# A change to a kernel

A Trainium2 kernel in raw Bass. Each change is traced through the code before it is run; then its result is given, and at the end why.

## The inputs

From the reference program:

~~~python
kernel_name = 'mk_vit_tower_d1_tok_img768_9ef5e4'
~~~

The reference program's inputs, by name, type and shape:

~~~text
x: float32 [4, 3, 224, 224]
L0_tok_p1_kqv_w: float32 [192, 27]
L0_tok_p1_kqv_b: float32 [192]
L0_tok_p1_proj_w: float32 [64, 64]
L0_tok_p1_proj_b: float32 [64]
L0_tok_p1_n1_g: float32 [27]
L0_tok_p1_n1_b: float32 [27]
L0_tok_p1_n2_g: float32 [64]
L0_tok_p1_n2_b: float32 [64]
L0_tok_p1_m1_w: float32 [64, 64]
L0_tok_p1_m1_b: float32 [64]
L0_tok_p1_m2_w: float32 [64, 64]
L0_tok_p1_m2_b: float32 [64]
L0_tok_p1_w: float32 [32, 64]
L0_tok_p2_kqv_w: float32 [192, 576]
L0_tok_p2_kqv_b: float32 [192]
L0_tok_p2_proj_w: float32 [64, 64]
L0_tok_p2_proj_b: float32 [64]
L0_tok_p2_n1_g: float32 [576]
L0_tok_p2_n1_b: float32 [576]
L0_tok_p2_n2_g: float32 [64]
L0_tok_p2_n2_b: float32 [64]
L0_tok_p2_m1_w: float32 [64, 64]
L0_tok_p2_m1_b: float32 [64]
L0_tok_p2_m2_w: float32 [64, 64]
L0_tok_p2_m2_b: float32 [64]
L0_tok_p2_w: float32 [32, 64]
L0_tok_proj_w: float32 [768, 576]
L0_tok_proj_b: float32 [768]
L0_attn_A: float32 [768, 16]
L0_attn_W_B: float32 [768, 16]
L0_attn_b_B: float32 [16]
L0_attn_W_C: float32 [768, 16]
L0_attn_b_C: float32 [16]
L0_attn_W_D: float32 [768, 1]
L0_attn_b_D: float32 [1]
L0_attn_p_Delta: float32 [768]
L0_ffn_enc_w: float32 [768, 64]
L0_ffn_enc_b: float32 [64]
L0_ffn_sw_w: float32 [64, 8]
L0_ffn_sw_b: float32 [8]
L0_ffn_w1: float32 [8, 768, 64]
L0_ffn_b1: float32 [8, 64]
L0_ffn_w2: float32 [8, 64, 768]
L0_ffn_b2: float32 [8, 768]
~~~

## The kernel

This version passes the check below. Parts that the changes do not touch are left out, as marked.

~~~python
from contextlib import ExitStack
import numpy as np
import concourse.bass as bass
from concourse import mybir
F32 = mybir.dt.float32
BF16 = mybir.dt.bfloat16
ALU = mybir.AluOpType
ACT = mybir.ActivationFunctionType
B = 4
IMG = 224
G = 4
F1 = 27
E = 64
M = 32
XP = IMG + 2
XROWS = XP + 1
T = 448
CH = 112
NCH = T // CH
U = 4
# ... lines 21 to 34 left out
def after(eng, s, count):
    if count > 0:
        eng.wait_ge(s, count)
# ... lines 38 to 41 left out
        def sb(name, shape):
            return ctx.enter_context(nc.sbuf_tensor(name, shape, F32))
        ps = ctx.enter_context(nc.psum_tensor("ps1", [128, 8, 512], F32))
        def bank(k, n=T, rows=128):
            return ps[0:rows, k, 0:n]
# ... lines 47 to 54 left out
        half = (slice(0, 64), slice(64, 128))
# ... lines 56 to 99 left out
        sq = sb("sq", [128, 2, T])
# ... lines 101 to 110 left out
        rs2 = sb("rs2", [128, 2, 2, T])
# ... lines 112 to 126 left out
        s_sq = sem("p1_squared")
        s_var = sem("p1_variance")
        s_ln = sem("p1_log_variance")
        s_rs = sem("p1_inverse_deviation")
# ... lines 131 to 149 left out
        s_dr = sem("p1_denominator_inverse")
# ... lines 151 to 164 left out
        s_z = sem("p1_zero_set")
# ... lines 166 to 434 left out
            def spread(a):
                return a.unsqueeze(1).to_broadcast([128, 2, 64])
# ... lines 437 to 548 left out
BP = BU // 2
NP = NU // 2
RV = BP + 6
# ... lines 552 to 556 left out
        first = BP * (b + 1) + 2 + 2 * (j // 2 if b == B - 1 else j)
# ... lines 558 to 560 left out
def performer2(nc, sem, w, c, t1, t2):
    with ExitStack() as ctx:
        def sb(name, shape):
            return ctx.enter_context(nc.sbuf_tensor(name, shape, F32))
        ps = ctx.enter_context(nc.psum_tensor("ps2", [128, 8, 512], F32))
        def bank(k, n=T, rows=128):
            return ps[0:rows, k, 0:n]
        half = (slice(0, 64), slice(64, 128))
# ... lines 569 to 615 left out
        rows = sb("rows", [128, 129])
# ... lines 617 to 642 left out
        rs2 = sb("rs22", [128, 2, 2, T])
# ... lines 644 to 654 left out
        s_set = sem("p2_buffers_set")
# ... lines 656 to 664 left out
        s_ms = sem("p2_mean_squared")
        s_va = sem("p2_variance")
        s_lv = sem("p2_log_variance")
        s_rs = sem("p2_inverse_deviation")
# ... lines 669 to 671 left out
        s_v = sem("p2_v_product")
# ... lines 673 to 686 left out
        s_dr = sem("p2_denominator_inverse")
# ... lines 688 to 724 left out
            def store(q):
                b, j = divmod(q, J2)
                sp.wait_ge(s_ob, q + 1)
                for i in range(U):
                    dst = bass.AP(t2.tensor, b * (E * T2ROWS * S2) + (1 + (j * U + i) * TR2) * S2,
                                  [[T2ROWS * S2, E], [1, T]])
                    sp.dma_start(dst, ob[half[i % 2], q % 2, i // 2, :]).then_inc(s_t2[q % 2], 16)
# ... lines 732 to 818 left out
            def taps(n, o):
                cols = slice(64 * o, 64 * o + 64)
                for j in range(3):
                    for g in range(2):
                        mm(ps[half[g], o, 0:T], wa[:, j, cols],
                           xt[:, 2 * (n % 3) + g, 0:TR2, j:j + 2 * S2 - 1:2], start=(j == 0), stop=False)
                for g in range(2):
                    mm(ps[half[g], o, 0:T], wc[:, 0, cols], x4[:, 2 * (n % 3) + g, :, 0:2 * S2 - 1:2],
                       start=False, stop=False)
# ... lines 828 to 1015 left out
        def _(dve):
# ... lines 1017 to 1089 left out
            for n in range(LAST):
                u = n % 2
                image = n // BP - 1
                first = n > BP and n % BP == 1 and n <= NP + 1
# ... lines 1094 to 1133 left out
S3 = S2 // 2
L = S3 * S3
TR3 = T // S3
J3 = S3 // TR3
D = 768
DC = D // 128
N = 16
Q = N // 4
NX = 8
NR = 64
MT = NX * NR // 128
STEPS = Q * DC
UNITS = B * J3
RING = 6
GW = T + 4
AR, YB, BS, BX, BF = 4, 4, 5, 6, 7
OWN = ()
FEW = NX + 1
# ... lines 1152 to 1157 left out
def tail(nc, sem, w, c, t2, w1c, xd, dd, bcd, out):
    with ExitStack() as ctx:
        def sb(name, shape, dt=F32):
            return ctx.enter_context(nc.sbuf_tensor(name, shape, dt))
        ps = ctx.enter_context(nc.psum_tensor("ps3", [128, 8, 512], F32))
        def bank(k, n=T, rows=slice(0, 128)):
            return ps[rows, k, 0:n]
        flat = ps[:, :, :].rearrange("p k n -> p (k n)")
        def decay(g):
            at = g // 2 * 1024 + g % 2 * GW
# ... lines 1168 to 1172 left out
        jm = sb("jm768", [128, 128])
        desc = sb("desc", [CH, NCH, NX])
        small = sb("small3", [128, 8])
        eps = small[:, 0:1]
        e8 = small[:, 1:2]
        cap = small[:, 2:3]
        wpa = sb("wpa", [128, 3, D])
        wpb = sb("wpb", [128, 3 * D])
        wma = sb("wma", [128, 3, FEW])
        wmb = sb("wmb", [64, 3, FEW])
# ... lines 1183 to 1190 stand in the diff
        bd = small[:, 6:7]
        aa = sb("aa", [128, 4 * STEPS])
        enc = sb("enc", [128, DC, NR])
        swb = sb("swb", [CH, NCH, NX])
        wv = sb("w1_or_w2", [128, MT * D])
        b1 = sb("b1", [128, MT])
        dg = sb("dg3", [128, 4 * STEPS, 32])
        x3 = sb("x3", [128, TR3 + 1, S2 + 2])
        h = sb("h3", [128, 3, DC, T])
        sq = sb("sq3", [128, 3, T])
        rs1 = sb("rs1", [128, T])
        rs2 = sb("rs2t", [128, T])
        bcs = sb("bcs", [128, T])
        dl = sb("dl", [128, DC, T])
# ... lines 1205 to 1211 left out
        ex = sb("ex", [CH, NCH, NX])
# ... lines 1213 to 1216 left out
        gm = sb("gm", [128, MT, T])
        ot = sb("ot", [CH, 2, D])
        ai, sel32, encb, wm = gm[:, 0, 0:4 * STEPS], gm[:, 1, 0:32], gm[:, 2, 0:CH], gm[:, 3, 0:6]
        few, up = slice(64, 64 + FEW), slice(64, 128)
        wpj = wpb[0:64, :].rearrange("p (j d) -> p j d", d=D)
        sel8 = wpb[few, 0:MT * 128].rearrange("p (m d) -> p m d", d=128)
        b2 = wpb[few, MT * 128:MT * 128 + D]
        rest = MT * 128 + D
        oh8 = wpb[few, rest:rest + T]
        xe = wpb[up, rest + T:rest + 2 * T]
# ... lines 1227 to 1237 stand in the diff
        s_wv = sem("t_expert_weights_loaded")
        s_set = sem("t_buffers_set")
# ... lines 1240 to 1245 left out
        s_pj = sem("t_projected")
        s_hw = sem("t_h_written")
        s_mu = sem("t_token_means_written")
        s_xst = sem("t_h_stored")
        s_dst = sem("t_delta_stored")
        s_bst = sem("t_bc_stored")
        s_xr = [sem("t_x_spread_even"), sem("t_x_spread_odd")]
        s_dr = [sem("t_delta_spread_even"), sem("t_delta_spread_odd")]
# ... lines 1254 to 1268 stand in the diff
        s_ea = sem("t_delta_exponential")
        s_l1 = sem("t_delta_logarithm")
        s_dl = sem("t_delta_written")
        s_a = sem("t_decay_written")
        s_v = sem("t_v_written")
# ... lines 1274 to 1280 left out
        s_cm = sem("t_states_times_c")
# ... lines 1282 to 1288 stand in the diff
        s_gl = sem("t_experts_gelu")
        s_lgp = sem("t_route_logits_product")
        s_r = sem("t_route_steps")
        s_rx = sem("t_route_exponentials")
        s_tr = sem("t_route_turned")
        s_oh = sem("t_route_copied")
        s_mk = sem("t_mask_product")
        s_gm = sem("t_experts_masked")
# ... lines 1297 to 1338 stand in the diff
                    after(sp, s_lb[q], 16 * (i - 1))
# ... lines 1340 to 1360 stand in the diff
            def spread_b(i, q):
                if i < UNITS:
                    sp.wait_ge(s_bst, 32 * (i + 1))
                    after(sp, s_v, STEPS * (i - 1) + STEPS - Q + q + 1)
                    spread_row(bt[:, q, :], i, 0, q).then_inc(s_lb[q], 16)
            def spread_c(i, q):
                if i < UNITS:
                    for own in (True, False):
                        k = max((k for k in range(q, STEPS, Q) if (k in OWN) == own), default=None)
# ... lines 1370 to 1372 left out
                    spread_row(ct[:, q, :], i, 1, q).then_inc(s_lc[q], 16)
# ... lines 1374 to 1380 stand in the diff
            sp.wait_ge(s_w1c, 16)
            load_x(1)
            store_h(0)
            store_bc(0)
# ... lines 1385 to 1416 stand in the diff
                        spread_c(i + 1, 0)
            sp.wait_ge(s_o, 2 * NCH * (UNITS - 1))
            sp.dma_start(w1, w1c).then_inc(s_wv, 16)
            sp.wait_ge(s_hm, MT * UNITS)
            sp.dma_start(w2, w["w2"]).then_inc(s_wv, 16)
        @block.gpsimd
        def _(pool):
# ... lines 1424 to 1443 left out
                   ALU.mult).then_inc(s_cm, 1)
# ... lines 1445 to 1450 stand in the diff
            pool.memset(v[:, :, :, 0:1], 0.0).then_inc(s_set, 1)
# ... lines 1452 to 1462 left out
            for k in range(STEPS - 2, STEPS):
                weigh_out(UNITS - 1, k)
# ... lines 1465 to 1508 stand in the diff
                if q == 0:
                    after(pe, s_hy, DC * i + dc)
                if k in OWN:
                    pe.wait_ge(s_cv, 2 * owned(n))
                else:
                    pe.wait_ge(s_cm, others(n))
                for g in range(4):
                    last = mm(ps[32 * g:32 * g + 32, YB, 0:T], dg[:, 4 * k + g, :], v[:, n % RING, g, 2:T + 2],
                              start=(q == 0), stop=False)
                last.then_inc(s_ns, 1)
# ... lines 1519 to 1552 stand in the diff
                    last.then_inc(s_tr, 1)
                for m in range(MT):
# ... lines 1555 to 1564 stand in the diff
                for o in range(2 * NCH):
                    if P_OUT[o] != k:
                        continue
                    ch, half = divmod(o, 2)
                    cs, lo = slice(ch * CH, ch * CH + CH), half * (D // 2)
                    if o == 0:
                        pe.wait_ge(s_gm, MT * (i + 1))
# ... lines 1572 to 1574 left out
                    into = ps[0:CH, pair_bank(o), :]
# ... lines 1576 to 1608 left out
        def _(act):
            fn = nc.scalar.activation
            def squares(i, ln, chunks):
                for dc in chunks:
                    if ln == 0:
                        act.wait_ge(s_hw, DC * i + dc + 1)
                    else:
                        act.wait_ge(s_hy, DC * i + dc + 1)
                    if dc >= 3:
# ... lines 1618 to 1654 stand in the diff
                n = STEPS * i + k
# ... lines 1656 to 1659 left out
            def start_states(i, k):
# ... lines 1661 to 1666 left out
                fn(v[:, n % RING, :, 1], st[:, 4 * k:4 * k + 4], ACT.Copy,
                   scale=0.0 if i % J3 == 0 else 1.0).then_inc(s_s0, 1)
            def free_pair(n, pair):
                i, k = divmod(n, STEPS)
                if k in OWN:
                    act.wait_ge(s_cv, 2 * owned(n) + pair - 1)
                    at = 4 * k + 2 * pair
                    fn(st[:, at:at + 2], decays(pair)[:, :, T - 1], ACT.Copy).then_inc(s_sv, 1)
                    act.wait_ge(s_sv, 2 * owned(n) + pair - 1)
                else:
                    act.wait_ge(s_sc, 2 * others(n) + pair - 1)
            def add_to_h(i, dc):
                act.wait_ge(s_hs, DC * i + dc + 1)
# ... lines 1680 to 1693 stand in the diff
                b, s = divmod(i, J3)
                if k == A_SQ2[0]:
                    after(act, s_var[0], DC * min(i + 2, UNITS))
                    squares(i, 1, range(0, 3))
# ... lines 1698 to 1714 stand in the diff
                        fn(gm[:, m, :], gm[:, m, :], ACT.Gelu, bias=b1[:, m:m + 1]).then_inc(s_gl, 1)
                    act.preload_act_table_set(BOTH)
                for o in range(2 * NCH):
                    if A_OUT[o] != k:
                        continue
                    ch, half = divmod(o, 2)
                    act.wait_ge(s_o, 2 * NCH * i + o + 1)
                    if half == 0:
                        after(act, s_out[ch % 2], 16 * (2 * i + ch // 2))
                    fn(ot[:, ch % 2, half * (D // 2):(half + 1) * (D // 2)], ps[0:CH, pair_bank(o), 0:D // 2],
                       ACT.Copy).then_inc(s_oa, 1)
                    if half == 1:
# ... lines 1727 to 1758 stand in the diff
        def _(dve):
            tt = nc.vector.tensor_tensor
            ts = nc.vector.tensor_scalar
            cp = nc.vector.tensor_copy
            stt = nc.vector.scalar_tensor_tensor
# ... lines 1764 to 1782 stand in the diff
                        dve.wait_ge(s_l1, 2 * i + half + 1)
                        for dc in range(3 * half, 3 * half + 3):
                            stt(dl[:, dc, :], bank(BF), pd[:, dc:dc + 1], dl[:, dc, :], ALU.add,
                                ALU.max).then_inc(s_dl, 1)
            def weigh(i, k, g):
                n = STEPS * i + k
                if g == 0:
                    dve.wait_ge(s_v, n + 1)
                dve.wait_ge(s_a, 4 * n + g // 2 * 2 + 2)
# ... lines 1792 to 1801 left out
            def own_scan(i, k, pair):
                n = STEPS * i + k
                first = i % J3 == 0
# ... lines 1805 to 1816 left out
            def step(i, k):
                for pair in range(2):
                    weigh(i, k, 2 * pair)
                    weigh(i, k, 2 * pair + 1)
                    if k in OWN:
                        own_scan(i, k, pair)
                    else:
                        scan(i, k, pair)
# ... lines 1825 to 1845 stand in the diff
                    dve.wait_ge(s_r, ROUTE * i + 1)
                    nc.vector.reduce_max(m1[:, :], lg, mybir.AxisListType.X).then_inc(s_r, 1)
                    dve.wait_ge(s_r, ROUTE * i + 2)
                    tt(lg, lg, over(m1[:, :]), ALU.subtract).then_inc(s_r, 1)
                if k == V_EQ:
                    dve.wait_ge(s_r, ROUTE * i + 3)
                    dve.wait_ge(s_rx, i + 1)
                    stt(hit, lg, 0.0, desc[:, :, :], ALU.is_equal, ALU.mult).then_inc(s_r, 1)
# ... lines 1854 to 1867 left out
                for m in range(MT):
# ... lines 1869 to 1871 left out
                    dve.wait_ge(s_mk, MT * i + m + 1)
                    tt(gm[:, m, :], gm[:, m, :], bank(pair_bank(m)), ALU.mult).then_inc(s_gm, 1)
# ... lines 1874 to 1876 left out
            ts(pd[:, :], pd[:, :], bd[:, :], None, ALU.add).then_inc(s_pd, 1)
            dve.wait_ge(s_pd, 2)
            ts(pc[:, :], pd[:, :], -1.0, CAP, ALU.mult, ALU.add).then_inc(s_pd, 1)
# ... lines 1880 to 1886 stand in the diff
            dve.wait_ge(s_pd, 7)
            tt(wpa[:, :, :], wpa[:, :, :], wma[:, :, NX:NX + 1].to_broadcast([128, 3, D]), ALU.subtract).then_inc(s_pd, 1)
            tt(wpj, wpj, wmb[:, :, NX:NX + 1].to_broadcast([64, 3, D]), ALU.subtract).then_inc(s_pd, 1)
            dve.wait_ge(s_pm, 1)
            nc.vector.reduce_sum(pm[:, :], bank(BF, DC), mybir.AxisListType.X).then_inc(s_pd, 1)
            dve.wait_ge(s_pd, 10)
            ts(pbias[:, :], pbias[:, :], pm[:, :], None, ALU.subtract).then_inc(s_pd, 1)
            tt(mub[:, :], pm[:, :], e8[:, :], ALU.mult).then_inc(s_pd, 1)
# ... lines 1895 to 1918 left out
def build(nc, w, c, out):
    t1 = nc.dram_tensor("tokens1", (B, E, T1ROWS, IMG), F32, kind="Internal").ap()
    t2 = nc.dram_tensor("tokens2", (B, E, T2ROWS, S2), F32, kind="Internal").ap()
    w1c = nc.dram_tensor("centred_w1", (128, DC, NX * NR), F32, kind="Internal").ap()
    xd = nc.dram_tensor("h_by_channel", (2, DC, 32, 4, T), F32, kind="Internal").ap()
    dd = nc.dram_tensor("delta_by_channel", (2, DC, 32, 4, T), F32, kind="Internal").ap()
# ... lines 1925 to 1930 left out
        def sem(name):
            sems.append(nc.alloc_semaphore(name))
            return sems[-1]
# ... lines 1934 to 1936 left out
def shape_constants():
# ... lines 1938 to 1966 left out
    c["c64bd"] = np.kron(np.eye(2), c["c64"]).astype(f)
# ... lines 1968 to 1973 stand in the diff
    c["desc"] = np.tile(np.arange(NX, 0, -1, dtype=f), (CH, NCH, 1))
# ... lines 1975 to 1979 left out
def layouts(a):
# ... lines 1981 to 2004 left out
    taps = t["p2_kqv_w"].reshape(192, E, 3, 3)
# ... lines 2006 to 2018 left out
    def chunks(m):
        return m.reshape((-1, 128) + m.shape[1:]).swapaxes(0, 1)
# ... lines 2021 to 2028 stand in the diff
    w["aa"] = s["A"].reshape(DC, 4, 32, Q, 4).transpose(2, 4, 0, 3, 1).reshape(128, 4 * STEPS)
    r = {k[len("L0_ffn_"):]: v for k, v in a.items() if k.startswith("L0_ffn_")}
    w["enc"], w["encb"] = chunks(r["enc_w"]), np.repeat(r["enc_b"][:, None], CH, 1)
    w["sw"], w["swb"] = r["sw_w"], np.tile(r["sw_b"], (CH, NCH, 1))
# ... lines 2033 to 2037 left out
def kernel(**inputs):
# ... lines 2039 to 2043 left out
    for group, into in ((host, w), (shape_constants(), c)):
        for name, a in group.items():
            a = np.ascontiguousarray(a)
            arrays["in_" + name] = a
            into[name] = nc.dram_tensor("in_" + name, a.shape, F32, kind="ExternalInput").ap()
# ... lines 2049 to 2052 left out
~~~

## The check

Each version is built for the chip and then run in the instruction-level simulator with its race detector on. The run must end, and the outputs must be finite and agree with the reference within bounds. A version can fail by a data race, a semaphore race, a deadlock, NaN or inf, wrong values, a read of memory that it has not written, or a refusal by the build. The simulator fills memory that was never written with NaN and refuses most reads of bytes that still belong to an earlier tile.

## Change 1, to the kernel above

~~~diff
--- before.py
+++ after.py
@@ -1183,8 +1183,8 @@
         pbias = sb("pbias", [128, DC])
         pm = small[:, 3:4]
         mub = small[:, 4:5]
-        wbc = sb("wbc", [128, DC, 48])
-        wz = sb("wz", [128, DC, 128])
+        wbc = sb("wbc", [128, DC, 49])
+        pick = sb("pick", [64, 2, 128])
         bbc = small[:, 5:6]
         pd = sb("pd", [128, DC])
         pc = sb("pc", [128, DC])
@@ -1227,11 +1227,12 @@
         sw = wpb[up, rest + 2 * T:rest + 2 * T + NX]
         w1 = wv[:, :].rearrange("p (c m) -> p c m", c=DC)
         w2 = wv[:, :].rearrange("p (m d) -> p m d", d=D)
-        br, cr = slice(0, N), slice(32, 32 + N)
+        br, cr, zr = slice(0, N), slice(32, 32 + N), slice(32, 33 + N)
+        low, mid, top = slice(0, 32), slice(32, 64), slice(96, 128)
         loads = [(ident[:, :], c["ident"]), (jm[:, :], c["jm768"]), (sel32[:, :], c["sel32"]),
                  (sel8, c["sel8"]), (desc[:, :, :], c["desc"]), (eps[:, :], c["eps64"]), (e8[:, :], c["e8"]),
                  (cap[:, :], c["cap"]), (wpa[:, :, :], w["wpa"]), (wpj, w["wpb"]), (pbias[:, :], w["pbias"]),
-                 (wbc[:, :, :], w["wbc"]), (wz[:, :, :], w["wz"]), (bbc[:, :], w["bbc"]), (pd[:, :], w["pd"]),
+                 (wbc[:, :, :], w["wbc"]), (pick[:, :, :], c["pick"]), (bbc[:, :], w["bbc"]), (pd[:, :], w["pd"]),
                  (bd[:, :], w["bd"]), (aa[:, :], w["aa"]), (enc[:, :, :], w["enc"]), (encb[up, :], w["encb"]),
                  (sw, w["sw"]), (swb[:, :, :], w["swb"]), (b1[:, :], w["b1"]), (b2, w["b2"])]
         s_w = sem("t_weights_loaded")
@@ -1254,15 +1255,12 @@
         s_lb = [sem(f"t_b_spread_{q}") for q in range(Q)]
         s_lc = [sem(f"t_c_spread_{q}") for q in range(Q)]
         s_sq = [sem("t_squared_1"), sem("t_squared_2")]
-        s_var = [sem("t_squares_summed_1"), sem("t_squares_summed_2")]
+        s_var = [sem("t_sums_1"), sem("t_sums_2")]
         s_ln = [sem("t_log_variance_1"), sem("t_log_variance_2")]
         s_rs = [sem("t_inverse_deviation_1"), sem("t_inverse_deviation_2")]
-        s_mean = sem("t_mean_2")
         s_ms = sem("t_mean_squared_2")
         s_vr = sem("t_variance_2")
-        s_z = sem("t_z_product")
-        s_zs = sem("t_z_scaled")
-        s_bc = sem("t_bc_product")
+        s_z = sem("t_z_spread")
         s_bn = sem("t_bc_scaled")
         s_bcs = sem("t_bc_written")
         s_mx = sem("t_delta_capped")
@@ -1282,7 +1280,7 @@
         s_ns = sem("t_states_summed")
         s_hs = sem("t_h_added")
         s_hy = sem("t_h_updated")
-        s_en = sem("t_encoded")
+        s_vs = sem("t_variance_spread_2")
         s_xe = sem("t_encoding_written")
         s_hm = sem("t_experts_in_product")
         s_he = sem("t_experts_in_written")
@@ -1297,42 +1295,50 @@
         s_o = sem("t_out_product")
         s_oa = sem("t_out_written")
         s_out = [sem("t_out_stored_even"), sem("t_out_stored_odd")]
-        P_PJ, P_MU, P_VAR, P_Z, P_BC = 1, 7, (8, 10), 11, 9
-        A_HW, A_MU, A_SQ, A_RS, A_MX, A_SP = 5, 11, (9, 13), 14, (16, 17), (17, 18)
-        V_Z, V_BC, V_DL = 15, 14, (18, 19)
-        P_SQ, P_MEAN, P_ENC, P_IN, P_LOG, P_TURN = (0, 2), 1, 4, 5, 6, 10
-        P_MASK, P_OUT = (12, 13, 14, 15), (16, 17, 18, 18, 19, 20, 21, 22)
-        A_SQ2, A_MS, A_RS2, A_EX, A_GL = (2, 4), 5, 7, 11, 14
-        A_OUT = (21, 22, 23, 23, 24, 25, 26, 27)
-        V_VAR, V_ENC, V_IN, V_LOG, V_EQ, V_OH, V_MASK = 6, 8, 9, 10, 12, 14, (16, 17, 18, 19)
-        ROUTE, TAIL = 9, 28
+        P_PJ, P_SUM, P_Z = (1, 3, 4, 5, 7, 8), (9, 11), 14
+        A_HW, A_SQ, A_MU, A_RS = (5, 6.5, 8, 9, 10.5, 12), (9.5, 12.5), 15, 14.5
+        A_MX, A_SP = (17, 17.5), ((18, 18.5), (19, 19.5))
+        V_BC, V_DL = 15, (18, 19)
+        P_SUM2, P_VAR, P_IN, P_LOG, P_TURN = (2, 4), 6, (9, 10, 13, 14), 8, 12
+        P_MASK, P_OUT = (15, 15, 17, 17), (18, 19, 20, 20, 21, 22, 23, 24)
+        A_SQ2, A_MS, A_RS2, A_EX, A_GL = (1, 5.5), 8, 9.5, 12, 17
+        A_OUT = (22, 22.5, 23.5, 24, 25, 26, 27, 28)
+        V_VAR, V_ENC, V_IN, V_LOG, V_EQ, V_OH, V_MASK = 7, 9, (12, 13, 15, 16), 11, 12, 14, (17, 17, 18, 18)
+        ROUTE, TAIL = 9, 29
         def means(i):
             return mu[few, i % 3, :] if i % 3 < 2 else bcs[few, :]
         def pair_bank(o):
             return BX if o % 2 == 0 else BS
+        def tap_bank(dc):
+            return BF if dc in (0, 2, 5) else BS
+        def in_bank(m):
+            return (BX, BF, BX, BS)[m]
+        lg = ps[0:CH, YB, 448:448 + NCH * NX].rearrange("p (h e) -> p h e", e=NX)
+        hit = ps[0:CH, YB, 448 + NCH * NX:448 + 2 * NCH * NX].rearrange("p (h e) -> p h e", e=NX)
         block = ctx.enter_context(nc.Block())
         @block.sync
         def _(sp):
             def load_x(i):
                 b, s = divmod(i, J3)
-                after(sp, s_pj, (DC + 1) * i)
+                after(sp, s_var[0], DC * i)
                 for par in range(2):
                     rows = TR3 + 1 - par
                     src = bass.AP(t2.tensor, b * (E * T2ROWS * S2) + s * (TR3 * 2 * S2) + par * S2,
                                   [[T2ROWS * S2, E], [2 * S2, rows], [1, S2]])
                     sp.dma_start(x3[64 * par:64 * par + 64, 0:rows, 1:S2 + 1], src).then_inc(s_x, 16)
-            def store(src, dst, i, s_st_, s_read):
+            def store(src, dst, i, s_st_, s_read, first, count):
                 for par in range(2):
                     after(sp, s_read[par], 16 * (DC // 2) * (i - 1))
                 for g in range(4):
-                    to = bass.AP(dst.tensor, (i % 2) * (D * T) + g * T, [[4 * T, 32], [128 * T, DC], [1, T]])
-                    sp.dma_start(to, src[32 * g:32 * g + 32]).then_inc(s_st_, 16)
+                    to = bass.AP(dst.tensor, (i % 2) * (D * T) + first * (128 * T) + g * T,
+                                 [[4 * T, 32], [128 * T, count], [1, T]])
+                    sp.dma_start(to, src[32 * g:32 * g + 32, first:first + count, :]).then_inc(s_st_, 16)
             def store_h(i):
                 sp.wait_ge(s_hw, DC * (i + 1))
-                store(h[:, i % 3], xd, i, s_xst, s_xr)
-            def store_delta(i):
-                sp.wait_ge(s_dl, DC * (i + 1))
-                store(dl, dd, i, s_dst, s_dr)
+                store(h[:, i % 3], xd, i, s_xst, s_xr, 0, DC)
+            def store_delta(i, half):
+                sp.wait_ge(s_dl, DC * i + 3 * half + 3)
+                store(dl, dd, i, s_dst, s_dr, 3 * half, 3)
             def store_bc(i):
                 sp.wait_ge(s_bcs, 2 * (i + 1))
                 for q in range(Q):
@@ -1340,21 +1346,24 @@
                     after(sp, s_lc[q], 16 * (i - 1))
                 sp.dma_start(bcd[i % 2, 0], bcs[br, :]).then_inc(s_bst, 16)
                 sp.dma_start(bcd[i % 2, 1], bcs[cr, :]).then_inc(s_bst, 16)
-            def spread(i, dc):
+            def spread_x(i, dc):
                 if i == UNITS:
                     return
                 if dc == 0:
                     sp.wait_ge(s_xst, 64 * (i + 1))
-                    sp.wait_ge(s_dst, 64 * (i + 1))
-                read = STEPS * i + Q * (dc - 1)
-                at = ((i % 2) * DC + dc) * (128 * T)
-                src = [[4 * T, 32], [0, 4], [1, 4 * T]]
-                after(sp, s_v, read)
+                after(sp, s_v, STEPS * i + Q * (dc - 1))
                 sp.dma_start(xr[:, dc % 2, :],
-                             bass.AP(xd.tensor, at, src)).then_inc(s_xr[dc % 2], 16)
-                after(sp, s_a, 4 * read)
+                             bass.AP(xd.tensor, ((i % 2) * DC + dc) * (128 * T), [[4 * T, 32], [0, 4], [1, 4 * T]])
+                             ).then_inc(s_xr[dc % 2], 16)
+            def spread_delta(i, dc):
+                if i == UNITS:
+                    return
+                if dc % 3 == 0:
+                    sp.wait_ge(s_dst, 128 * i + (64 if dc == 0 else 128))
+                after(sp, s_a, 4 * (STEPS * i + Q * (dc - 1)))
                 sp.dma_start(dr[:, dc % 2, :, :].rearrange("p i t -> p (i t)"),
-                             bass.AP(dd.tensor, at, src)).then_inc(s_dr[dc % 2], 16)
+                             bass.AP(dd.tensor, ((i % 2) * DC + dc) * (128 * T), [[4 * T, 32], [0, 4], [1, 4 * T]])
+                             ).then_inc(s_dr[dc % 2], 16)
             def spread_row(dst, i, which, q):
                 return sp.dma_start(dst, bass.AP(bcd.tensor, ((i % 2) * 2 + which) * (N * T) + 4 * q * T,
                                                  [[0, 32], [T, 4], [1, T]]))
@@ -1374,7 +1383,7 @@
             for dst, src in loads:
                 sp.dma_start(dst, src).then_inc(s_w, 16)
             sp.dma_start(w1, w["w1"]).then_inc(s_wv, 16)
-            sp.wait_ge(s_set, 8)
+            sp.wait_ge(s_set, 9)
             load_x(0)
             sp.wait_ge(s_pd, 16)
             sp.dma_start(w1c, w1).then_inc(s_w1c, 16)
@@ -1385,32 +1394,37 @@
             for q in range(Q):
                 spread_b(0, q)
                 spread_c(0, q)
-            store_delta(0)
-            spread(0, 0)
+            spread_x(0, 0)
+            store_delta(0, 0)
+            spread_delta(0, 0)
+            store_delta(0, 1)
             for i in range(UNITS):
                 for k in range(STEPS):
                     if k % 4 == 0 and k < STEPS - 4:
-                        spread(i, k // 4 + 1)
+                        spread_x(i, k // 4 + 1)
+                        spread_delta(i, k // 4 + 1)
                     if i >= 1 and k == 0:
                         spread_b(i, 3)
                     if i >= 1 and k < 3:
                         spread_c(i, k + 1)
-                    if k == 1 and i >= 2:
+                    if k == 4 and i >= 2:
                         sp.wait_ge(s_o, 2 * NCH * (i - 1))
                         sp.dma_start(w1, w1c).then_inc(s_wv, 16)
-                    if k == 10 and i + 2 < UNITS:
+                    if k == 13 and i + 2 < UNITS:
                         load_x(i + 2)
-                    if k == 11 and i >= 1:
+                    if k == 15 and i >= 1:
                         sp.wait_ge(s_hm, MT * i)
                         sp.dma_start(w2, w["w2"]).then_inc(s_wv, 16)
                     if k == 12 and i + 1 < UNITS:
                         store_h(i + 1)
                     if k == 17 and i + 1 < UNITS:
                         store_bc(i + 1)
-                    if k == 19 and i + 1 < UNITS:
-                        store_delta(i + 1)
-                    if k == 20:
-                        spread(i + 1, 0)
+                    if k == 19:
+                        spread_x(i + 1, 0)
+                    if k == 20 and i + 1 < UNITS:
+                        store_delta(i + 1, 0)
+                        spread_delta(i + 1, 0)
+                        store_delta(i + 1, 1)
                     if k > 20:
                         spread_b(i + 1, k - 21)
                     if k == 23:
@@ -1445,6 +1459,7 @@
             pool.memset(x3[:, :, :], 0.0).then_inc(s_set, 1)
             pool.memset(st[:, :], 0.0).then_inc(s_set, 1)
             pool.memset(eq[:, :, :], 0.0).then_inc(s_set, 1)
+            pool.memset(bcs[:, :], 0.0).then_inc(s_set, 1)
             pool.memset(wma[:, :, :], 0.0).then_inc(s_set, 1)
             pool.memset(wmb[:, :, :], 0.0).then_inc(s_set, 1)
             pool.memset(v[:, :, :, T + 2:GW], 0.0).then_inc(s_set, 1)
@@ -1465,44 +1480,59 @@
         @block.tensor
         def _(pe):
             mm = nc.tensor.matmul
-            def squares_sum(i, ln, into, chunks):
-                for dc in chunks:
-                    pe.wait_ge(s_sq[ln], DC * i + dc + 1)
-                    mm(into, jm[:, :], sq[:, dc % 3, :], start=(dc == 0), stop=(dc == DC - 1)).then_inc(s_var[ln], 1)
             def over_chunks(into, weights, i):
                 for dc in range(DC):
                     last = mm(into, weights(dc), h[:, i % 3, dc, :], start=(dc == 0), stop=(dc == DC - 1))
                 return last
-            def taps(into, even, odd):
-                for j in range(3):
+            def tap(into, even, odd, j):
+                if j < 3:
                     mm(into, even(j), x3[:, 0:TR3, j:j + 2 * S3 - 1:2], start=(j == 0), stop=False)
-                for j in range(3):
-                    last = mm(into, odd(j), x3[0:64, 1:TR3 + 1, j:j + 2 * S3 - 1:2], start=False, stop=(j == 2))
-                last.then_inc(s_pj, 1)
+                else:
+                    return mm(into, odd(j - 3), x3[0:64, 1:TR3 + 1, j - 3:j - 4 + 2 * S3:2], start=False,
+                              stop=(j == 5))
+            def sums_1(i, chunks):
+                for dc in chunks:
+                    pe.wait_ge(s_sq[0], DC * i + dc + 1)
+                    mm(ps[0:49, BS, 0:T], wbc[:, dc, :], h[:, i % 3, dc, :], start=(dc == 0), stop=(dc == DC - 1))
+                    tap(ps[few, BS, 0:T], lambda j: wma[:, j, :], lambda j: wmb[:, j, :], dc)
+                    mm(ps[top, BS, 0:T], jm[:, 0:32], sq[:, dc % 3, :], start=(dc == 0),
+                       stop=(dc == DC - 1)).then_inc(s_var[0], 1)
+            def sums_2(i, chunks):
+                for dc in chunks:
+                    pe.wait_ge(s_sq[1], DC * i + dc + 1)
+                    mm(ps[up, BX, 0:T], enc[:, dc, :], h[:, i % 3, dc, :], start=(dc == 0), stop=(dc == DC - 1))
+                    mm(ps[low, BX, 0:T], jm[:, 0:32], h[:, i % 3, dc, :], start=(dc == 0), stop=(dc == DC - 1))
+                    mm(ps[mid, BX, 0:T], jm[:, 0:32], sq[:, dc % 3, :], start=(dc == 0),
+                       stop=(dc == DC - 1)).then_inc(s_var[1], 1)
             def front(i, k):
-                if P_PJ <= k < P_PJ + DC:
-                    dc = k - P_PJ
+                for dc in range(DC):
+                    if P_PJ[dc] != k:
+                        continue
                     cols = slice(128 * dc, 128 * dc + 128)
                     if dc == 0:
                         pe.wait_ge(s_x, 32 * (i + 1))
                         after(pe, s_dl, DC * i)
-                    else:
-                        pe.wait_ge(s_hw, DC * i + dc)
-                    taps(bank(BF), lambda j: wpa[:, j, cols], lambda j: wpj[:, j, cols])
-                if k == P_MU:
+                    if dc == 1:
+                        after(pe, s_oa, 2 * NCH * (i - 2))
+                        after(pe, s_bcs, 2 * i)
+                    if dc >= 2:
+                        pe.wait_ge(s_hw, DC * i + dc - 1)
+                    if dc == 5:
+                        pe.wait_ge(s_hw, DC * i + 3)
+                        after(pe, s_ln[1], i - 1)
+                    for j in range(6):
+                        last = tap(bank(tap_bank(dc)), lambda j: wpa[:, j, cols], lambda j: wpj[:, j, cols], j)
+                    last.then_inc(s_pj, 1)
+                if k == P_SUM[0]:
+                    pe.wait_ge(s_hw, DC * i + 5)
+                    sums_1(i, range(0, 3))
+                if k == P_SUM[1]:
+                    sums_1(i, range(3, DC))
+                if k == P_Z:
+                    pe.wait_ge(s_bcs, 2 * (i + 1))
                     pe.wait_ge(s_hw, DC * (i + 1))
-                    taps(ps[few, BF, 0:T], lambda j: wma[:, j, :], lambda j: wmb[:, j, :])
-                if k == P_VAR[0]:
-                    pe.wait_ge(s_mu, i + 1)
-                    squares_sum(i, 0, bank(BF), range(0, 3))
-                if k == P_VAR[1]:
-                    squares_sum(i, 0, bank(BF), range(3, DC))
-                if k == P_Z:
-                    pe.wait_ge(s_ln[0], i + 1)
-                    over_chunks(bank(BF), lambda dc: wz[:, dc, :], i).then_inc(s_z, 1)
-                if k == P_BC:
-                    after(pe, s_he, MT * (i - 1))
-                    over_chunks(ps[0:48, BS, 0:T], lambda dc: wbc[:, dc, :], i).then_inc(s_bc, 1)
+                    after(pe, s_he, MT * (i - 2) + 2)
+                    mm(bank(BF), pick[mid, 0, :], bcs[mid, :], start=True, stop=True).then_inc(s_z, 1)
             def step(i, k):
                 dc, q = divmod(k, Q)
                 n = STEPS * i + k
@@ -1519,34 +1549,39 @@
                 if q == Q - 1:
                     mm(bank(YB), ident[:, :], h[:, i % 3, dc, :], start=False, stop=True).then_inc(s_hs, 1)
             def mlp(i, k):
-                if k == P_SQ[0]:
-                    after(pe, s_oa, 2 * NCH * i)
-                    pe.wait_ge(s_bcs, 2 * min(i + 2, UNITS))
-                    squares_sum(i, 1, bank(BS), range(0, 3))
-                if k == P_MEAN:
-                    pe.wait_ge(s_hy, DC * (i + 1))
-                    over_chunks(bank(BX), lambda dc: jm[:, :], i).then_inc(s_mean, 1)
-                if k == P_SQ[1]:
-                    squares_sum(i, 1, bank(BS), range(3, DC))
-                if k == P_ENC:
-                    pe.wait_ge(s_ms, i + 1)
-                    over_chunks(ps[up, BX, 0:T], lambda dc: enc[:, dc, :], i).then_inc(s_en, 1)
-                if P_IN <= k < P_IN + MT:
-                    m = k - P_IN
+                if k == P_SUM2[0]:
+                    after(pe, s_oa, 2 * NCH * i - 1)
+                    sums_2(i, range(0, 3))
+                if k == P_SUM2[1]:
+                    sums_2(i, range(3, DC))
+                if k == P_VAR:
+                    pe.wait_ge(s_vr, i + 1)
+                    pe.wait_ge(s_hw, min(DC * (i + 2) + 3, DC * UNITS))
+                    mm(bank(BF), pick[mid, 1, :], rs2[mid, :], start=True, stop=True).then_inc(s_vs, 1)
+                for m in range(MT):
+                    if P_IN[m] != k:
+                        continue
                     if m == 0:
                         pe.wait_ge(s_wv, 16 * (2 * i + 1))
+                        pe.wait_ge(s_xe, i + 1)
+                    if m == 1:
                         pe.wait_ge(s_ln[1], i + 1)
-                    else:
-                        pe.wait_ge(s_he, MT * i + m)
-                    over_chunks(bank(BS), lambda dc: w1[:, dc, 128 * m:128 * m + 128], i).then_inc(s_hm, 1)
+                        pe.wait_ge(s_hw, DC * min(i + 3, UNITS))
+                    if m == 2:
+                        pe.wait_ge(s_oh, i + 1)
+                    if m == 3:
+                        pe.wait_ge(s_bcs, 2 * min(i + 3, UNITS))
+                        pe.wait_ge(s_mu, min(i + 3, UNITS))
+                    over_chunks(bank(in_bank(m)), lambda dc: w1[:, dc, 128 * m:128 * m + 128], i).then_inc(s_hm, 1)
                 if k == P_LOG:
                     pe.wait_ge(s_xe, i + 1)
+                    after(pe, s_r, ROUTE * i)
                     for ch in range(NCH):
-                        at = NX * ch
-                        last = mm(ps[0:CH, BX, at:at + NX], xe[:, ch * CH:ch * CH + CH], sw, start=True, stop=True)
+                        last = mm(lg[:, ch, :], xe[:, ch * CH:ch * CH + CH], sw, start=True, stop=True)
                     last.then_inc(s_lgp, 1)
                 if k == P_TURN:
                     pe.wait_ge(s_r, ROUTE * (i + 1))
+                    pe.wait_ge(s_he, MT * i + 1)
                     for ch in range(NCH):
                         last = mm(ps[few, BX, ch * CH:ch * CH + CH], eq[:, ch, :], ident[0:CH, 0:CH],
                                   start=True, stop=True)
@@ -1555,10 +1590,9 @@
                     if P_MASK[m] != k:
                         continue
                     if m == 0:
-                        pe.wait_ge(s_oh, i + 1)
+                        pe.wait_ge(s_he, MT * i + 3)
                     if m == 1:
-                        pe.wait_ge(s_bcs, 2 * min(i + 3, UNITS))
-                        pe.wait_ge(s_he, MT * (i + 1))
+                        pe.wait_ge(s_he, MT * i + 4)
                     if m >= 2:
                         pe.wait_ge(s_gm, MT * i + m - 1)
                     mm(bank(pair_bank(m)), sel8[:, m, :], oh8, start=True, stop=True).then_inc(s_mk, 1)
@@ -1618,37 +1652,40 @@
                         act.wait_ge(s_var[ln], DC * i + dc - 2)
                     fn(sq[:, dc % 3, :], h[:, i % 3, dc, :], ACT.Square).then_inc(s_sq[ln], 1)
             def front(i, k):
-                dc = k - A_HW
-                if 0 <= dc < DC:
-                    act.wait_ge(s_pj, (DC + 1) * i + dc + 1)
+                for dc in range(DC):
+                    if A_HW[dc] != k:
+                        continue
+                    act.wait_ge(s_pj, DC * i + dc + 1)
                     if dc == 0:
                         after(act, s_o, 2 * NCH * (i - 2))
-                    fn(h[:, i % 3, dc, :], bank(BF), ACT.Identity, bias=pbias[:, dc:dc + 1]).then_inc(s_hw, 1)
-                if k == A_MU:
-                    act.wait_ge(s_pj, (DC + 1) * (i + 1))
-                    fn(means(i), ps[few, BF, 0:T], ACT.Identity, bias=mub[few, :]).then_inc(s_mu, 1)
+                    fn(h[:, i % 3, dc, :], bank(tap_bank(dc)), ACT.Identity, bias=pbias[:, dc:dc + 1]).then_inc(s_hw, 1)
                 if k == A_SQ[0]:
                     after(act, s_var[1], DC * (i - 1))
                     squares(i, 0, range(0, 3))
                 if k == A_SQ[1]:
                     squares(i, 0, range(3, DC))
+                if k == A_MU:
+                    act.wait_ge(s_var[0], DC * (i + 1))
+                    fn(means(i), ps[few, BS, 0:T], ACT.Identity, bias=mub[few, :]).then_inc(s_mu, 1)
                 if k == A_RS:
                     act.wait_ge(s_var[0], DC * (i + 1))
                     after(act, s_bcs, 2 * i)
-                    fn(rs1[:, :], bank(BF), ACT.Ln, bias=eps[:, :]).then_inc(s_ln[0], 1)
-                    act.wait_ge(s_ln[0], i + 1)
-                    fn(rs1[:, :], rs1[:, :], ACT.Exp, scale=-0.5).then_inc(s_rs[0], 1)
+                    for rows in (low, mid):
+                        fn(rs1[rows, :], ps[top, BS, 0:T], ACT.Ln, bias=eps[top, :]).then_inc(s_ln[0], 1)
+                    act.wait_ge(s_ln[0], 2 * (i + 1))
+                    fn(rs1[0:64, :], rs1[0:64, :], ACT.Exp, scale=-0.5).then_inc(s_rs[0], 1)
                 for half in range(2):
                     if k == A_MX[half]:
-                        act.wait_ge(s_zs, i + 1)
-                        after(act, s_dst, 64 * i)
+                        act.wait_ge(s_z, i + 1)
+                        after(act, s_dst, 128 * i)
                         for dc in range(3 * half, 3 * half + 3):
                             fn(dl[:, dc, :], bank(BF), ACT.Relu, scale=-1.0, bias=pc[:, dc:dc + 1]).then_inc(s_mx, 1)
                 for half in range(2):
-                    if k == A_SP[half]:
-                        part = dl[:, 3 * half:3 * half + 3, :]
+                    part = dl[:, 3 * half:3 * half + 3, :]
+                    if k == A_SP[half][0]:
                         act.wait_ge(s_mx, DC * i + 3 * half + 3)
                         fn(part, part, ACT.Exp, scale=-1.0, bias=cap[:, :]).then_inc(s_ea, 1)
+                    if k == A_SP[half][1]:
                         act.wait_ge(s_ea, 2 * i + half + 1)
                         fn(part, part, ACT.Ln, bias=1.0).then_inc(s_l1, 1)
             def keep_states(i, k):
@@ -1680,14 +1717,14 @@
                 if dc == 0:
                     act.wait_ge(s_xst, 64 * (i + 1))
                 fn(h[:, i % 3, dc, :], bank(YB), ACT.Copy).then_inc(s_hy, 1)
-            def step(i, k):
+            def step(i, k, pair):
                 dc, q = divmod(k, Q)
                 n = STEPS * i + k
-                if q == 0:
+                if q == 0 and pair == 0:
                     act.wait_ge(s_dr[dc % 2], 16 * ((DC // 2) * i + dc // 2 + 1))
-                for g in range(4):
-                    if g % 2 == 0 and n > 0:
-                        free_pair(n - 1, g // 2)
+                if n > 0:
+                    free_pair(n - 1, pair)
+                for g in range(2 * pair, 2 * pair + 2):
                     fn(decay(g), dr[:, dc % 2, g, :], ACT.Exp,
                        scale=aa[:, 4 * k + g:4 * k + g + 1]).then_inc(s_a, 1)
             def mlp(i, k):
@@ -1698,17 +1735,16 @@
                 if k == A_SQ2[1]:
                     squares(i, 1, range(3, DC))
                 if k == A_MS:
-                    act.wait_ge(s_mean, i + 1)
-                    fn(rs2[:, :], bank(BX), ACT.Square).then_inc(s_ms, 1)
+                    act.wait_ge(s_var[1], DC * (i + 1))
+                    fn(rs2[mid, :], ps[low, BX, 0:T], ACT.Square).then_inc(s_ms, 1)
                 if k == A_RS2:
-                    act.wait_ge(s_vr, i + 1)
-                    fn(rs2[:, :], bank(BS), ACT.Ln, bias=eps[:, :]).then_inc(s_ln[1], 1)
+                    act.wait_ge(s_vs, i + 1)
+                    fn(rs2[:, :], bank(BF), ACT.Ln, bias=eps[:, :]).then_inc(s_ln[1], 1)
                     act.wait_ge(s_ln[1], i + 1)
                     fn(rs2[:, :], rs2[:, :], ACT.Exp, scale=-0.5).then_inc(s_rs[1], 1)
                 if k == A_EX:
                     act.wait_ge(s_r, ROUTE * i + 3)
-                    fn(ex[:, :, :], ps[0:CH, BX, 0:NCH * NX].rearrange("p (h e) -> p h e", e=NX),
-                       ACT.Exp).then_inc(s_rx, 1)
+                    fn(ex[:, :, :], lg, ACT.Exp).then_inc(s_rx, 1)
                 if k == A_GL:
                     for m in range(MT):
                         act.wait_ge(s_he, MT * i + m + 1)
@@ -1727,32 +1763,37 @@
                         act.wait_ge(s_oa, 2 * NCH * i + o + 1)
                         dst = bass.AP(out.tensor, b * (L * D) + s * (T * D) + ch * CH * D, [[D, CH], [1, D]])
                         act.dma_start(dst, ot[:, ch % 2, :]).then_inc(s_out[ch % 2], 16)
+            def others_due(i, k):
+                if i >= 2 and k + STEPS < TAIL:
+                    mlp(i - 2, k + STEPS)
+                if i >= 1:
+                    mlp(i - 1, k)
+                if i + 1 < UNITS:
+                    front(i + 1, k)
             act.sem_inc(s_in, 1)
             act.wait_ge(s_w, 16 * len(loads))
             act.wait_ge(s_pd, 16)
-            act.wait_ge(s_set, 8)
+            act.wait_ge(s_set, 9)
             act.preload_act_table_set(BOTH)
-            for k in range(STEPS):
-                front(0, k)
+            for k in range(2 * STEPS):
+                front(0, k / 2)
             for i in range(UNITS + 1):
                 for k in range(TAIL if i == UNITS else STEPS):
-                    if i >= 1 and k == 3:
-                        add_to_h(i - 1, DC - 1)
-                    if i < UNITS and k >= 7 and k % 4 == 3:
-                        add_to_h(i, k // 4 - 1)
                     if i < UNITS:
                         start_states(i, k)
-                        step(i, k)
+                        step(i, k, 0)
+                    if i >= 1 and k == 2:
+                        add_to_h(i - 1, DC - 1)
+                    if i < UNITS and k >= 6 and k % 4 == 2:
+                        add_to_h(i, k // 4 - 1)
+                    others_due(i, k)
                     if i >= 1 and k == 0:
                         keep_states(i - 1, STEPS - 1)
                     elif i < UNITS and k > 0:
                         keep_states(i, k - 1)
-                    if i >= 2 and k + STEPS < TAIL:
-                        mlp(i - 2, k + STEPS)
-                    if i >= 1:
-                        mlp(i - 1, k)
-                    if i + 1 < UNITS:
-                        front(i + 1, k)
+                    if i < UNITS:
+                        step(i, k, 1)
+                    others_due(i, k + 0.5)
             for k in range(2):
                 act.wait_ge(s_out[k], 32 * UNITS)
         @block.vector
@@ -1764,19 +1805,15 @@
             def over(a2):
                 return a2.unsqueeze(2).to_broadcast([CH, NCH, NX])
             def front(i, k):
-                if k == V_Z:
-                    dve.wait_ge(s_rs[0], i + 1)
-                    dve.wait_ge(s_z, i + 1)
-                    tt(bank(BF), bank(BF), rs1[:, :], ALU.mult).then_inc(s_zs, 1)
                 if k == V_BC:
                     dve.wait_ge(s_rs[0], i + 1)
-                    dve.wait_ge(s_bc, i + 1)
                     after(dve, s_bst, 32 * i)
-                    rows = ps[0:48, BS, 0:T]
-                    tt(rows, rows, rs1[0:48, :], ALU.mult).then_inc(s_bn, 1)
+                    after(dve, s_z, i)
+                    rows = ps[0:49, BS, 0:T]
+                    tt(rows, rows, rs1[0:49, :], ALU.mult).then_inc(s_bn, 1)
                     dve.wait_ge(s_bn, i + 1)
                     stt(bcs[br, :], ps[br, BS, 0:T], bbc[br, :], rs1[br, :], ALU.add, ALU.mult).then_inc(s_bcs, 1)
-                    ts(bcs[cr, :], ps[cr, BS, 0:T], bbc[cr, :], None, ALU.add).then_inc(s_bcs, 1)
+                    ts(bcs[zr, :], ps[zr, BS, 0:T], bbc[zr, :], None, ALU.add).then_inc(s_bcs, 1)
                 for half in range(2):
                     if k == V_DL[half]:
                         dve.wait_ge(s_mx, DC * (i + 1))
@@ -1825,21 +1862,18 @@
             def mlp(i, k):
                 if k == V_VAR:
                     dve.wait_ge(s_ms, i + 1)
-                    dve.wait_ge(s_var[1], DC * (i + 1))
-                    tt(bank(BS), bank(BS), rs2[:, :], ALU.subtract).then_inc(s_vr, 1)
+                    tt(rs2[mid, :], ps[mid, BX, 0:T], rs2[mid, :], ALU.subtract).then_inc(s_vr, 1)
                 if k == V_ENC:
                     dve.wait_ge(s_rs[1], i + 1)
-                    dve.wait_ge(s_en, i + 1)
                     after(dve, s_lgp, i)
                     tt(xe, ps[up, BX, 0:T], rs2[up, :], ALU.mult).then_inc(s_xe, 1)
-                if V_IN <= k < V_IN + MT:
-                    m = k - V_IN
+                for m in range(MT):
+                    if V_IN[m] != k:
+                        continue
                     dve.wait_ge(s_hm, MT * i + m + 1)
                     if m == 0:
                         after(dve, s_o, 2 * NCH * i)
-                    tt(gm[:, m, :], bank(BS), rs2[:, :], ALU.mult).then_inc(s_he, 1)
-                lg = ps[0:CH, BX, 0:NCH * NX].rearrange("p (h e) -> p h e", e=NX)
-                hit = ps[0:CH, BX, NCH * NX:2 * NCH * NX].rearrange("p (h e) -> p h e", e=NX)
+                    tt(gm[:, m, :], bank(in_bank(m)), rs2[:, :], ALU.mult).then_inc(s_he, 1)
                 if k == V_LOG:
                     dve.wait_ge(s_lgp, i + 1)
                     tt(lg, lg, swb[:, :, :], ALU.add).then_inc(s_r, 1)
@@ -1880,7 +1914,7 @@
             nc.vector.reduce_sum(wm[:, 0:3], wpa[:, :, :], mybir.AxisListType.X).then_inc(s_pd, 1)
             nc.vector.reduce_sum(wm[0:64, 3:6], wpj, mybir.AxisListType.X).then_inc(s_pd, 1)
             nc.vector.memset(ps[:, 0:AR, :], 0.0).then_inc(s_set, 1)
-            dve.wait_ge(s_set, 8)
+            dve.wait_ge(s_set, 9)
             dve.wait_ge(s_pd, 5)
             ts(wma[:, :, NX], wm[:, 0:3], 1.0 / D, None, ALU.mult).then_inc(s_pd, 1)
             ts(wmb[:, :, NX], wm[0:64, 3:6], 1.0 / D, None, ALU.mult).then_inc(s_pd, 1)
@@ -1968,6 +2002,9 @@
     c["c64dup"] = np.tile(c["c64"], (1, 2))
     c["jm768"] = np.full((128, 128), 1.0 / D, f)
     c["sel8"] = (np.arange(NX * NR).reshape(1, MT, 128) // NR == np.arange(FEW)[:, None, None]).astype(f)
+    c["pick"] = np.zeros((64, 2, 128), f)
+    c["pick"][48, 0] = 1.0
+    c["pick"][32, 1] = 1.0
     c["sel32"] = np.repeat(np.eye(32, dtype=f), 4, 0)
     c["e8"] = (np.arange(128) == 64 + NX).astype(f)[:, None]
     c["cap"] = np.full((128, 1), CAP, f)
@@ -2021,8 +2058,7 @@
     w["wpa"], w["wpb"] = by_parity(t["proj_w"].reshape(D, E, 3, 3))
     w["pbias"] = chunks(t["proj_b"])
     s = {k[len("L0_attn_"):]: v for k, v in a.items() if k.startswith("L0_attn_")}
-    w["wbc"] = chunks(np.concatenate([s["W_B"], np.zeros((D, 32 - N), f), s["W_C"]], 1))
-    w["wz"] = chunks(np.repeat(s["W_D"], 128, 1))
+    w["wbc"] = chunks(np.concatenate([s["W_B"], np.zeros((D, 32 - N), f), s["W_C"], s["W_D"]], 1))
     w["bbc"] = np.concatenate([s["b_B"], np.zeros(32 - N, f), s["b_C"], np.zeros(80, f)])[:, None]
     w["pd"] = chunks(s["p_Delta"])
     w["bd"] = np.tile(s["b_D"], 128)[:, None]
~~~

### Trace

1. The diff in order.
   - `wbc` grows to 49 columns, `wz` goes, `pick` [64,2,128] comes; new row slices `zr`, `low`, `mid`, `top`; the load list follows.
   - `s_mean`, `s_zs`, `s_bc`, `s_en` go; `s_vs` comes; `s_z` and `s_var` change meaning.
   - New schedule constants; `tap_bank` (BF/BS), `in_bank` (BX, BF, BX, BS); `lg` and `hit` move to bank YB, columns 448 to 511.
   - Sync queue: `load_x` waits `s_var[0]`; delta is stored in halves; x and delta spreads are split.
   - Pool: one memset of `bcs`; `s_set` target 8 becomes 9.
   - PE: `sums_1` in BS, `sums_2` in BX, taps alternating banks, `pick` broadcasts into BF, new waits for the experts and logits.
   - ACT: `front` reads `tap_bank(dc)`, reads sums by quadrant, half steps `k + 0.5`.
   - DVE: `V_BC` on 49 rows, variance in `rs2[mid]`, `gm` from `in_bank(m)`.
   - Host: `c["pick"]`, `w["wbc"]` with W_D appended.

2. Space. Per partition `wz` gives back 6·128·4 = 3072 bytes; `wbc` adds 24 and `pick` adds 1024. SBUF use shrinks. YB columns: T is 448, NCH·NX = 32, so `lg` is 448..479 and `hit` 480..511, which ends exactly at 512.

3. Shapes of the loads. W_B 16, zeros 16, W_C 16, W_D 1 make 49 columns, as `wbc` has. `pick[48,0]` selects row 48, which is the z row of `zr` = 32..48. `pick[32,1]` selects row 32 of `rs2[mid]`. Both matmuls contract partitions 32..63 on both operands, so start partitions agree.

4. Are all bytes under `pick[mid, 0]`'s moving operand written? `zr` writes only rows 32..48 of `bcs`; rows 49..63 would be unwritten by this stage, and the matmul reads them too. `pool.memset(bcs[:, :], 0.0)` writes them, and DVE waits `s_set` at 9. `rs2[mid]` gets all 32 rows from `ps[low]`. That closes.

5. Accumulation in `sums_1`. Three groups are open together in BS: rows 0..48 (quadrants 0 and 1), 64..72 (quadrant 2), 96..127 (quadrant 3). The Trainium skill's PSUM page says the clearing of written bits covers a bank times the quadrants written, so the groups are independent. `sums_2` splits BX into quadrant 0, quadrant 1 and quadrants 2 and 3; same result.

6. The odd taps: `j - 3:j - 4 + 2 * S3:2` for j = 3 gives 0 to 2·S3−1, the former slice for j = 0. Start at j = 0 and stop at j = 5 bracket the group.

7. The tap banks, by hand. `tap_bank` gives dc 0 BF, 1 BS, 2 BF, 3 BS, 4 BS, 5 BF. The PE waits, for i = 0:
   - dc 0: `s_x`.
   - dc 1: both `after` calls have counts at or below 0.
   - dc 2: `s_hw` ≥ 1, so dc 0 has been read out of BF.
   - dc 3: `s_hw` ≥ 2, so dc 1 has been read out of BS.
   - dc 4: `pe.wait_ge(s_hw, DC * i + dc - 1)` gives `s_hw` ≥ 3.
   - dc 5: ≥ 4 from the same line and ≥ 3 from its own.

8. Does `s_hw` ≥ 3 free BS for dc 4? ACT increments `s_hw` once per chunk, in order dc 0..5, so 3 means dc 0, 1 and 2 have left their banks. The previous user of BS is dc 3, whose read `fn(h[:, i % 3, dc, :], bank(tap_bank(dc)), ...)` raises the count to 4. Two-back waiting is right for a strict alternation, but dc 3 and dc 4 are neighbours in the same bank.

9. Could another wait supply the fourth count? In the prologue, front(0) has P_PJ = (1, 3, 4, 5, 7, 8); dc 3 is at 5 and dc 4 at 7, and nothing in `front` stands at 6 or between. `P_SUM[0]` = 9 and its `s_hw` ≥ 5 come after the dc 4 matmuls. Unit 0 has no earlier unit whose state steps or `mlp` would intervene. ACT's read of dc 3 waits for `s_pj` ≥ 4, which PE posts at the end of dc 3's taps, and PE then needs only the older `s_hw` = 3 to begin dc 4. ACT finishes dc 2, then starts the dc 3 read of BS; PE starts the first dc 4 tap into BS at the same count. Both touch rows 0..127, columns 0..447.

10. A middle trip, front(i+1) beside step(i): `P_VAR` = 6 in `mlp(i - 1)` waits `s_hw` ≥ DC·(i+1)+3, again 3 chunks of that unit and not 4. ACT reads dc 3 at slot 9 while PE writes dc 4 at slot 7, so the gap only widens. The main PE loop lines are left out, but no printed wait of slot 7 gives count 4.

11. Consequence. The first dc 4 matmul has `start=True` and overwrites what ACT is reading; h chunk 3 may come out as chunk 4. The PSUM page also makes PE write and ACT read in one bank and quadrant a collision.

12. Other places. dc 5 into BF: previous user is dc 2, `s_hw` ≥ 4 covers it. `sums_1` in BS at `s_hw` ≥ 5 follows dc 4's read. `in_bank` m = 1 in BF waits `s_ln[1]` ≥ i+1 and later `s_hw`. These close.

13. `lg` in YB: DVE touches rows 0..111 of YB at V_LOG 11 and V_EQ 12, while `step` on PE adds states into `ps[32g.., YB, 0:T]`. Steps 9 to 11 wait `s_cm` or `s_cv`, not `s_r`. Nothing printed separates PE writes from DVE accesses by bank and quadrant, a second possible conflict. The logits matmul with `start=True` at slot 8 also clears YB's bits, harmless only if it falls between groups; the order with `step` is in left-out lines.

14. Weighing. The build meets nothing illegal in the printed operands. The missing fourth count at dc 4 is present in unit 0, before any state step, on every schedule: the PE write and the ACT read of BS are unordered. The YB sharing comes later. At dc 4 wrong values would follow only from the same overlap, so the race detector should name a data race first.

Verdict before the run: it fails with a data race (chance of passing: 4 in 100).

### Result

The version failed with a data race.

~~~text
PsumBankConflict: PSUM bank conflict (core 0): Activation READ(ps3) and the earlier PE WRITE(ps3) both use PSUM bank 5, partitions 0-31, and nothing orders them: the earlier instruction is PE instruction #7804 and engine Activation is only synchronized with PE instructions through #7798.
Prior Instruction I-27414 :  PE Matmult out=[dt.float32@ps3_set+2560:[[4096, 128], [1, 448]]] in=[dt.float32@x3_set+116:[[1026, 64], [114, 8], [2, 56]], dt.float32@wpb_set+2048:[[2304, 64], [1, 128]]] start_tensor_calc=False stop_tensor_calc=True tile_size=(64, 128) tile_position=(0, 0)  update:S[t_projected]++1
Current Instruction I-37407 : ACT Activation wait:S[t_projected]>=4 out=[dt.float32@h3_set+1344:[[8064, 128], [1, 448]]] in=[dt.float32@ps3_set+2560:[[4096, 128], [1, 448]], dt.float32@pbias_set+3:[[6, 128], [1, 1]], 1, 0] func=ActivationFunctionType.Identity  update:S[t_h_written]++1
~~~

## Trying a fix

Steps 8 to 11: the Activation read, waiting `t_projected` at 4, is chunk 3; PE #7804 is chunk 4's last tap, both in bank 5. Chunk 4 must await `s_hw` 4. Step 13's YB sharing is the same slip: routing moves to BX, before `in_bank(0)`.

~~~diff
--- before.py
+++ after.py
@@ -1304,5 +1304,5 @@
         A_SQ2, A_MS, A_RS2, A_EX, A_GL = (1, 5.5), 8, 9.5, 12, 17
         A_OUT = (22, 22.5, 23.5, 24, 25, 26, 27, 28)
-        V_VAR, V_ENC, V_IN, V_LOG, V_EQ, V_OH, V_MASK = 7, 9, (12, 13, 15, 16), 11, 12, 14, (17, 17, 18, 18)
+        V_VAR, V_ENC, V_IN, V_LOG, V_EQ, V_OH, V_MASK = 7, 9, (13, 13, 15, 16), 11, 12, 14, (17, 17, 18, 18)
         ROUTE, TAIL = 9, 29
         def means(i):
@@ -1314,6 +1314,6 @@
         def in_bank(m):
             return (BX, BF, BX, BS)[m]
-        lg = ps[0:CH, YB, 448:448 + NCH * NX].rearrange("p (h e) -> p h e", e=NX)
-        hit = ps[0:CH, YB, 448 + NCH * NX:448 + 2 * NCH * NX].rearrange("p (h e) -> p h e", e=NX)
+        lg = ps[0:CH, BX, 448:448 + NCH * NX].rearrange("p (h e) -> p h e", e=NX)
+        hit = ps[0:CH, BX, 448 + NCH * NX:448 + 2 * NCH * NX].rearrange("p (h e) -> p h e", e=NX)
         block = ctx.enter_context(nc.Block())
         @block.sync
@@ -1517,5 +1517,5 @@
                         after(pe, s_bcs, 2 * i)
                     if dc >= 2:
-                        pe.wait_ge(s_hw, DC * i + dc - 1)
+                        pe.wait_ge(s_hw, DC * i + (dc if dc == 4 else dc - 1))
                     if dc == 5:
                         pe.wait_ge(s_hw, DC * i + 3)
@@ -1564,5 +1564,5 @@
                     if m == 0:
                         pe.wait_ge(s_wv, 16 * (2 * i + 1))
-                        pe.wait_ge(s_xe, i + 1)
+                        pe.wait_ge(s_r, ROUTE * (i + 1))
                     if m == 1:
                         pe.wait_ge(s_ln[1], i + 1)
~~~

Chunk 4 now follows chunk 3's read. In BX the logits follow `s_xe`, and expert product 0 follows all nine `s_r` steps; its DVE read moves to slot 13, since at 12 it would precede `V_EQ` and deadlock. PE then waits at slot 9 for DVE slot 12, which likely needs only state step 6 through the ring of six. `V_VAR` at 7 waits for ACT slot 8, so a left-out DVE order could still deadlock. Chance of passing: 66 in 100.

The patched version passed the check.

The check confirms that the two waits, the move to BX and the later DVE read hold together; no hunk was run alone, so the need for the YB move is not proven, and the patched version was not run on a chip. The YB sharing is a separate suspicion and not the same slip, as the try calls it: at dc 4 a wait is one count short, while for YB no printed wait orders the engines. The dc 4 count cures the reported fault exactly. The patch gives up the YB placement and the overlap of expert product 0 with routing. The deadlock feared over `V_VAR` and left-out lines did not occur.

## Why change 1 failed

The rule that decides the case: two engines on one PSUM bank and quadrant must be ordered. It comes from the message and from the Trainium skill's PSUM page. Before the change all chunks shared `BF`, and the wait `DC * i + dc` made each chunk follow its predecessor's read. A chip is exposed too: the page says such overlap raises `PSUM_COLLISION` and that colliding readers mostly get wrong data.

The trace in hindsight. The forecast of a data race was right, and steps 7 to 9 decided it. Step 10's "the gap only widens" does not follow from the slots it gives: `P_PJ` and `A_HW` give slots 7 and 9 in the prologue as well, a difference of 2 both times. Step 12's "previous user is dc 2" holds only where no `P_VAR` matmul runs: once `mlp(i - 1)` runs beside `front(i + 1)`, that matmul writes `BF` at slot 6, before dc 5 at slot 8. Its conclusion stands, because `after(pe, s_ln[1], i - 1)` waits for ACT's read of that matmul.

Step 13 named a second fault, `lg` and `hit` in YB beside `step`'s matmuls. It is likely real but was not run, since the check stopped first; the order inside slot 8 rests on left-out lines. The patched version does not have it, because `lg` and `hit` sit in BX there. The failing run settles the dc 4 doubt alone.

To carry over. When a change spreads chunks over PSUM banks, list for each chunk the previous user of its bank and check that some wait, direct or through another engine, orders the new write after that user's read, above all where neighbours share a bank.
